# Zero-filled padding rows for the expert-sorted token buffer: staging tensor, tail copies and spare tiles

A Trainium2 kernel in raw Bass, reviewed for correctness before it was run.

## The reference

~~~python
import numpy as np
import jax
import jax.numpy as jnp
def _softmax(x, axis=-1):
    return jax.nn.softmax(x, axis=axis)
def _gelu(x):
    return jax.nn.gelu(x, approximate=True)
def _silu(x):
    return jax.nn.silu(x)
def _sigmoid(x):
    return jax.nn.sigmoid(x)
def _layernorm(x, axis=-1, eps=1e-5):
    m = jnp.mean(x, axis=axis, keepdims=True)
    v = jnp.var(x, axis=axis, keepdims=True)
    return (x - m) / jnp.sqrt(v + eps)
def _scatter_add(tgt, idx, src, axis=0):
    return tgt.at[idx].add(src)
def _segment_sum(src, seg, n):
    return jax.ops.segment_sum(src, seg, n)
kernel_name = 'mk_conv_attn_hybrid_d2_conv_nchw256_a6ef21'
def setup_inputs(seed: int = 0):
    np.random.seed(seed)
    _w = jnp.asarray
    def _rec_inputs():
        import jax
        import jax.numpy as jnp
        _gk = jax.random.key(seed)
        x = -0.0002928 + 1 * jax.random.normal(jax.random.fold_in(_gk, 1), (4, 256, 64, 64), jnp.float32)
        return x
    x = _rec_inputs()
    def _L0_conv_setup():
        import jax, jax.numpy as jnp
        import numpy as np
        K_SIZE = 3
        PAD = K_SIZE // 2
        EPS = 1e-05
        def _forward(x, Wq, bq, Wk, bk, Wv, bv, Wo, bo):
            B, C, H, W = x.shape
            mean = jnp.mean(x, axis=(2, 3), keepdims=True)
            var = jnp.var(x, axis=(2, 3), keepdims=True)
            xn = (x - mean) * jax.lax.rsqrt(var + EPS)
            p = jnp.pad(xn, ((0, 0), (0, 0), (PAD, PAD), (PAD, PAD)))
            p = jnp.transpose(p, (0, 2, 3, 1))
            xc = jnp.transpose(xn, (0, 2, 3, 1))
            scale = jnp.asarray(C, x.dtype) ** (-0.5)
            q = (xc @ Wq + bq) * scale
            kf = p @ Wk + bk
            vf = p @ Wv + bv
            Kw = jnp.stack([kf[:, dh:dh + H, dw:dw + W, :] for dh in range(K_SIZE) for dw in range(K_SIZE)], axis=3)
            Vw = jnp.stack([vf[:, dh:dh + H, dw:dw + W, :] for dh in range(K_SIZE) for dw in range(K_SIZE)], axis=3)
            logits = jnp.einsum('bhwc,bhwnc->bhwn', q, Kw)
            attn = jax.nn.softmax(logits, axis=-1)
            ctx = jnp.einsum('bhwn,bhwnc->bhwc', attn, Vw)
            out = ctx @ Wo + bo
            return jnp.transpose(out, (0, 3, 1, 2))
        key = jax.random.key(seed)
        ks = jax.random.split(key, 9)
        B, C, H, W = (4, 256, 64, 64)
        Cout = 256
        sc = 1.0 / np.sqrt(C)
        return {'x': jax.random.normal(ks[0], (B, C, H, W), dtype=jnp.float32), 'Wq': jax.random.normal(ks[1], (C, C), dtype=jnp.float32) * sc, 'bq': jax.random.normal(ks[2], (C,), dtype=jnp.float32) * 0.02, 'Wk': jax.random.normal(ks[3], (C, C), dtype=jnp.float32) * sc, 'bk': jax.random.normal(ks[4], (C,), dtype=jnp.float32) * 0.02, 'Wv': jax.random.normal(ks[5], (C, C), dtype=jnp.float32) * sc, 'bv': jax.random.normal(ks[6], (C,), dtype=jnp.float32) * 0.02, 'Wo': jax.random.normal(ks[7], (C, Cout), dtype=jnp.float32) * sc, 'bo': jax.random.normal(ks[8], (Cout,), dtype=jnp.float32) * 0.02}
    _L0_conv_all = _L0_conv_setup()
    _L0_conv_in = {k: v for k, v in _L0_conv_all.items() if k in ('Wq', 'bq', 'Wk', 'bk', 'Wv', 'bv', 'Wo', 'bo', )}
    del _L0_conv_all
    def _L1_attn_setup():
        import jax, jax.numpy as jnp
        import numpy as np
        ATTWSIZE = 64
        def _windowed_sum(v, w):
            cs = jnp.cumsum(v, axis=1)
            T = v.shape[1]
            shifted = jnp.pad(cs, ((0, 0), (w, 0), (0, 0)))[:, :T, :]
            return cs - shifted
        key = jax.random.key(seed)
        k1, k2, k3 = jax.random.split(key, 3)
        B, T, D, A = (32, 4096, 256, 128)
        x = jax.random.normal(k1, (B, T, D), dtype=jnp.float32)
        Wp = jax.random.normal(k2, (A, D), dtype=jnp.float32) / np.sqrt(D).astype(np.float32)
        bp = jnp.zeros((A,), dtype=jnp.float32)
        Wg = jax.random.normal(k3, (1, A), dtype=jnp.float32) / np.sqrt(A).astype(np.float32)
        return {'x': x, 'Wp': Wp, 'bp': bp, 'Wg': Wg}
    _L1_attn_all = _L1_attn_setup()
    _L1_attn_in = {k: v for k, v in _L1_attn_all.items() if k in ('Wp', 'bp', 'Wg', )}
    del _L1_attn_all
    def _L1_ffn_setup():
        import jax, jax.numpy as jnp
        import numpy as np
        NUM_EXPERTS = 8
        TOP_K = 2
        B, S, D = (8, 8192, 256)
        def _moe(tokens, router_w, w1, b1, w2, b2):
            N = tokens.shape[0]
            E = router_w.shape[0]
            logits = tokens.astype(jnp.float32) @ router_w.astype(jnp.float32).T
            probs = jax.nn.softmax(logits, axis=-1)
            rw, re = jax.lax.top_k(probs, TOP_K)
            if TOP_K > 1:
                rw = rw / jnp.maximum(rw.sum(-1, keepdims=True), 1e-12)
            rw = rw.astype(tokens.dtype)
            combine = jnp.zeros((N, E), tokens.dtype).at[jnp.arange(N)[:, None], re].set(rw)
            out = tokens
            for e in range(E):
                h = jax.nn.gelu(tokens @ w1[e] + b1[e], approximate=False)
                y = h @ w2[e] + b2[e]
                out = out + combine[:, e:e + 1] * y
            return out
        key = jax.random.key(seed)
        ks = jax.random.split(key, 4)
        scale = 1.0 / np.sqrt(D).astype(np.float32)
        return {'input_embeddings': jax.random.normal(ks[0], (B, S, D), jnp.float32), 'router_w': jax.random.normal(ks[1], (NUM_EXPERTS, D), jnp.float32) * scale, 'w1': jax.random.normal(ks[2], (NUM_EXPERTS, D, D), jnp.float32) * scale, 'b1': jnp.zeros((NUM_EXPERTS, D), jnp.float32), 'w2': jax.random.normal(ks[3], (NUM_EXPERTS, D, D), jnp.float32) * scale, 'b2': jnp.zeros((NUM_EXPERTS, D), jnp.float32)}
    _L1_ffn_all = _L1_ffn_setup()
    _L1_ffn_in = {k: v for k, v in _L1_ffn_all.items() if k in ('router_w', 'w1', 'b1', 'w2', 'b2', )}
    del _L1_ffn_all
    return {
        "x": x,
        "L0_conv_Wq": _L0_conv_in["Wq"],
        "L0_conv_bq": _L0_conv_in["bq"],
        "L0_conv_Wk": _L0_conv_in["Wk"],
        "L0_conv_bk": _L0_conv_in["bk"],
        "L0_conv_Wv": _L0_conv_in["Wv"],
        "L0_conv_bv": _L0_conv_in["bv"],
        "L0_conv_Wo": _L0_conv_in["Wo"],
        "L0_conv_bo": _L0_conv_in["bo"],
        "L1_attn_Wp": _L1_attn_in["Wp"],
        "L1_attn_bp": _L1_attn_in["bp"],
        "L1_attn_Wg": _L1_attn_in["Wg"],
        "L1_ffn_router_w": _L1_ffn_in["router_w"],
        "L1_ffn_w1": _L1_ffn_in["w1"],
        "L1_ffn_b1": _L1_ffn_in["b1"],
        "L1_ffn_w2": _L1_ffn_in["w2"],
        "L1_ffn_b2": _L1_ffn_in["b2"],
    }
def reference(x, L0_conv_Wq, L0_conv_bq, L0_conv_Wk, L0_conv_bk, L0_conv_Wv, L0_conv_bv, L0_conv_Wo, L0_conv_bo, L1_attn_Wp, L1_attn_bp, L1_attn_Wg, L1_ffn_router_w, L1_ffn_w1, L1_ffn_b1, L1_ffn_w2, L1_ffn_b2):
    import jax
    import jax.numpy as jnp
    def _L0_conv_ref(x, Wq, bq, Wk, bk, Wv, bv, Wo, bo):
        import jax, jax.numpy as jnp
        import numpy as np
        K_SIZE = 3
        PAD = K_SIZE // 2
        EPS = 1e-05
        def _forward(x, Wq, bq, Wk, bk, Wv, bv, Wo, bo):
            B, C, H, W = x.shape
            mean = jnp.mean(x, axis=(2, 3), keepdims=True)
            var = jnp.var(x, axis=(2, 3), keepdims=True)
            xn = (x - mean) * jax.lax.rsqrt(var + EPS)
            p = jnp.pad(xn, ((0, 0), (0, 0), (PAD, PAD), (PAD, PAD)))
            p = jnp.transpose(p, (0, 2, 3, 1))
            xc = jnp.transpose(xn, (0, 2, 3, 1))
            scale = jnp.asarray(C, x.dtype) ** (-0.5)
            q = (xc @ Wq + bq) * scale
            kf = p @ Wk + bk
            vf = p @ Wv + bv
            Kw = jnp.stack([kf[:, dh:dh + H, dw:dw + W, :] for dh in range(K_SIZE) for dw in range(K_SIZE)], axis=3)
            Vw = jnp.stack([vf[:, dh:dh + H, dw:dw + W, :] for dh in range(K_SIZE) for dw in range(K_SIZE)], axis=3)
            logits = jnp.einsum('bhwc,bhwnc->bhwn', q, Kw)
            attn = jax.nn.softmax(logits, axis=-1)
            ctx = jnp.einsum('bhwn,bhwnc->bhwc', attn, Vw)
            out = ctx @ Wo + bo
            return jnp.transpose(out, (0, 3, 1, 2))
        return _forward(x, Wq, bq, Wk, bk, Wv, bv, Wo, bo)
    def _L1_attn_ref(x, Wp, bp, Wg):
        import jax, jax.numpy as jnp
        import numpy as np
        ATTWSIZE = 64
        def _windowed_sum(v, w):
            cs = jnp.cumsum(v, axis=1)
            T = v.shape[1]
            shifted = jnp.pad(cs, ((0, 0), (w, 0), (0, 0)))[:, :T, :]
            return cs - shifted
        proj = jnp.tanh(jnp.einsum('btd,ad->bta', x, Wp) + bp)
        g = jax.nn.sigmoid(jnp.einsum('bta,oa->bto', proj, Wg))
        wx = g * x
        num = _windowed_sum(wx, ATTWSIZE)
        den = _windowed_sum(g, ATTWSIZE)
        return num / den
    def _L1_ffn_ref(input_embeddings, router_w, w1, b1, w2, b2):
        import jax, jax.numpy as jnp
        import numpy as np
        NUM_EXPERTS = 8
        TOP_K = 2
        B, S, D = (8, 8192, 256)
        def _moe(tokens, router_w, w1, b1, w2, b2):
            N = tokens.shape[0]
            E = router_w.shape[0]
            logits = tokens.astype(jnp.float32) @ router_w.astype(jnp.float32).T
            probs = jax.nn.softmax(logits, axis=-1)
            rw, re = jax.lax.top_k(probs, TOP_K)
            if TOP_K > 1:
                rw = rw / jnp.maximum(rw.sum(-1, keepdims=True), 1e-12)
            rw = rw.astype(tokens.dtype)
            combine = jnp.zeros((N, E), tokens.dtype).at[jnp.arange(N)[:, None], re].set(rw)
            out = tokens
            for e in range(E):
                h = jax.nn.gelu(tokens @ w1[e] + b1[e], approximate=False)
                y = h @ w2[e] + b2[e]
                out = out + combine[:, e:e + 1] * y
            return out
        b, s, d = input_embeddings.shape
        tokens = input_embeddings.reshape(b * s, d)
        return _moe(tokens, router_w, w1, b1, w2, b2).reshape(b, s, d)
    def _gn(v, G=32, eps=1e-5):
        B_, C_, H_, W_ = v.shape
        g = v.reshape(B_, G, C_ // G, H_, W_)
        m = jnp.mean(g, axis=(2, 3, 4), keepdims=True)
        s = jnp.var(g, axis=(2, 3, 4), keepdims=True)
        return ((g - m) / jnp.sqrt(s + eps)).reshape(v.shape)
    def _ln_c(v, eps=1e-6):
        m = jnp.mean(v, axis=1, keepdims=True)
        s = jnp.var(v, axis=1, keepdims=True)
        return (v - m) / jnp.sqrt(s + eps)
    def _ln_t(v, eps=1e-5):
        m = jnp.mean(v, axis=-1, keepdims=True)
        s = jnp.var(v, axis=-1, keepdims=True)
        return (v - m) / jnp.sqrt(s + eps)
    def _to_tokens(v):
        B_, C_, H_, W_ = v.shape
        return v.reshape(B_, C_, H_ * W_).transpose(0, 2, 1)
    def _from_tokens(t, like):
        B_, C_, H_, W_ = like.shape
        return t.transpose(0, 2, 1).reshape(B_, C_, H_, W_)
    x = x + _L0_conv_ref(_gn(x), L0_conv_Wq, L0_conv_bq, L0_conv_Wk, L0_conv_bk, L0_conv_Wv, L0_conv_bv, L0_conv_Wo, L0_conv_bo)
    t = _to_tokens(x)
    t = t + _L1_attn_ref(_ln_t(t), L1_attn_Wp, L1_attn_bp, L1_attn_Wg)
    t = t + _L1_ffn_ref(_ln_t(t), L1_ffn_router_w, L1_ffn_w1, L1_ffn_b1, L1_ffn_w2, L1_ffn_b2)
    x = _from_tokens(t, x)
    return x
_drawn_inputs = setup_inputs
def setup_inputs(seed=0):
    import zlib
    import numpy as np
    out = dict(_drawn_inputs(seed))
    spreads = {'L1_attn_bp': (0.0, 2.0), 'L1_ffn_b1': (0.0, 0.333), 'L1_ffn_b2': (0.0, 0.1)}
    factors = {'L0_conv_bq': 4.208, 'L0_conv_bk': 64.0}
    for name, (base, spread) in spreads.items():
        noise = np.random.default_rng([zlib.crc32(name.encode()), seed]).standard_normal(out[name].shape)
        drawn = base * np.exp(spread * noise) if base else spread * noise
        out[name] = jnp.asarray(drawn.astype(out[name].dtype))
    for name, factor in factors.items():
        out[name] = (out[name] * factor).astype(out[name].dtype)
    return out
~~~

## The kernel before

This version produced NaN or inf:

~~~text
NonfiniteError: sent has 27136 nan elements, 20.54263565891473%
~~~

Parts that the change does not touch are left out, as marked.

~~~python
import concourse.bass as bass
from concourse import mybir
from contextlib import ExitStack
LAG = {"N": -2, "A": -1, "V": -1, "B": 0, "C": 1, "D": 2, "E": 3, "S": 4}
EVERY = {}
def stage_runs(stage, at, blocks):
    return 0 <= at < blocks and at % EVERY.get(stage, 1) == 0
def stage_count(stage, at, blocks):
    return -(-min(max(at, 0), blocks) // EVERY.get(stage, 1))
class Iteration:
    def __init__(self, base, off, blocks):
        self.base, self.off, self.blocks = base, off, blocks
    def runs(self, stage):
        if self.base is not None:
            return True
        return stage_runs(stage, self.off - LAG[stage], self.blocks)
    def block(self, stage):
        at = self.off - LAG[stage]
        return at if self.base is None else self.base * 2 + at
    def pair(self, stage, back=0):
        at = (self.off - LAG[stage] - back) // 2
        return at if self.base is None else self.base + at
    def parity(self, stage):
        return (self.off - LAG[stage]) % 2
    def before(self):
        return Iteration(self.base, self.off - 1, self.blocks)
    def after(self):
        return Iteration(self.base, self.off + 1, self.blocks)
class Signal:
    def __init__(self, sem, order):
        self.sem, self.order = sem, order.split()
    def count(self, it, event):
# ... lines 33 to 40 left out
        for e in self.order:
            lag = LAG[e[0]]
            if it.base is None:
                n += stage_count(e[0], it.off - lag, it.blocks)
            else:
                n += it.off - lag
                slope += 2
        return n if it.base is None else it.base * slope + n
# ... lines 49 to 55 left out
def hybrid(nc, x, wqT, wkT, wvT, wo, bq, bk, bv, bo, wpT, bp, wg, rwT, w1, b1, w2, b2, out):
# ... lines 57 to 61 left out
    ALU = mybir.AluOpType
    ACT = mybir.ActivationFunctionType
    AX = mybir.AxisListType
    P = 128
    NI, C, H, W = x.shape
    CC = C // P
    HW = H * W
    NT = NI * HW
    ROWS = 8
    BT = ROWS * W
    KT = BT // P
    IB = H // ROWS
    NB = NI * IB
    PW = W + 2
    NBR = 4 * PW
    REAL = 4 * W
    VC = KT + 1
    EVERY["V"] = IB
    A = wpT.shape[1]
    E = rwT.shape[1]
    WIN = 64
    SCALE = float(C) ** -0.5
    EPS, TOKEN_EPS = 1e-5, 1e-5
    FAR = 1e30
    CAP = NT + BT
    NJ = 2 * NT // BT + E
    NJ += NJ % 2
    SPARE = NJ - 2 * NT // BT
    ROOM = E * CAP + SPARE * BT
    xv = x.rearrange("i (c p) h w -> p c i (h w)", p=P)
    ov = out.rearrange("i (c p) h w -> p c i (h w)", p=P)
    ctx = ExitStack()
    with ctx:
        def sb(name, shape, dt=f32):
            return ctx.enter_context(nc.sbuf_tensor(name, shape, dt))
        def sem(name):
            return ctx.enter_context(nc.semaphore(name))
        def sig(name, order):
            return Signal(sem(name), order)
        residual_v = nc.dram_tensor("residual", [NB, P, KT * C], f32).ap()
        sent = nc.dram_tensor("sent", [ROOM, C + 2], f32).ap()
        answers = nc.dram_tensor("answers", [2 * NT + 2 * (E + SPARE) * BT, C], f32).ap()
        ident = sb("ident", [P, P])
        group = sb("group", [P, P])
        ones = sb("ones", [P, P])
        onesb = sb("onesb", [P, P], bf16)
        earlier = sb("earlier", [P, P], bf16)
        far2 = sb("far2", [P, NBR])
        edge = sb("edge", [P, 1])
        halves = sb("halves", [P, 2, 4])
        expert_ids = sb("expert_ids", [P, E])
        wqk2 = sb("wqk2", [P, 2, CC, C], f32r)
        wvo2 = sb("wvo2", [P, 2, CC, C + 2], f32r)
        rw_s = sb("rw_s", [P, CC, E])
        band_cur = sb("band_cur", [P, P], f32r)
        band_prev = sb("band_prev", [P, P], f32r)
        r_bias = sb("r_bias", [P, CC, 1])
        q_const = sb("q_const", [P, 1])
        o_bias = sb("o_bias", [P, CC, 1])
        wp_s = sb("wp_s", [P, CC, A])
        bp_s = sb("bp_s", [P, 1])
        wg_s = sb("wg_s", [P, 1])
        tab = sb("tab", [P, 6, CC, NB])
        w1_s = sb("w1_s", [P, E, CC, C], f32r)
        w2_s = sb("w2_s", [P, E, CC, C], f32r)
        rT = sb("rT", [P, 2, 2, CC, BT], f32r)
        band = sb("band", [P, 2, 2, CC, (ROWS + 2) * W], f32r)
        blank = sb("blank", [P, 1, C])
        b2_all = sb("b2_all", [P, E, C])
        b1_all = sb("b1_all", [P, E, CC])
        places = sb("places", [P, NB * KT])
        XROWS = 3
# ... lines 134 to 136 left out
        row_i = sb("row_i", [P, NJ], i32)
        tail_i = sb("tail_i", [P, E], i32)
        tail_id = sb("tail_id", [P, E + SPARE, KT, 2])
        mix = sb("mix", [P, NB * KT, 2])
        base = sb("base", [P, 1, E])
        base0 = sb("base0", [P, 1, E])
        m_bank = [ctx.enter_context(nc.psum_tensor(f"m_bank{i}", [P, 512], f32)) for i in range(4)]
        s_bank = [ctx.enter_context(nc.psum_tensor(f"s_bank{i}", [P, 512], f32)) for i in range(2)]
        t_bank = ctx.enter_context(nc.psum_tensor("t_bank", [P, 512], f32))
        o_bank = ctx.enter_context(nc.psum_tensor("o_bank", [P, 512], f32))
        prep = ExitStack()
        def pb(name, shape, dt=f32):
            return prep.enter_context(nc.sbuf_tensor(name, shape, dt))
# ... lines 150 to 163 left out
        XR = 8
# ... lines 165 to 187 left out
        def load_rows(eng, blk):
            img, row, slot = blk // IB, blk % IB, blk % XROWS
            for at, n, r in ((W, BT, row * ROWS), (0, W, (row * ROWS + H - 1) % H),
                             (W + BT, W, (row * ROWS + ROWS) % H)):
                src = xv[:, :, bass.ds(img, 1), bass.ds(r * W, n)]
                eng.dma_start(raw[:, slot, :, at:at + n], src).then_inc(x_in[slot], 16)
        with nc.Block() as block:
            @block.sync
            def _(eng):
# ... lines 197 to 205 left out
                if NI > 1:
                    with eng.Fori(1, NI) as img:
                        for i in range(XR):
                            eng.wait_ge(x_done[i], img)
                            eng.dma_start(xs[:, i, :, :],
                                          xv[:, :, bass.ds(img, 1), i * BT:(i + 1) * BT])\
                               .then_inc(x_seen[i], 16)
                for blk in range(XROWS):
# ... lines 214 to 343 left out
            def _(eng):
# ... lines 345 to 347 left out
                eng.wait_ge(w_in, 16 * 12)
                eng.tensor_copy(bqb[:, :, :], bq_s[:, :, :].broadcast_to([P, CC, P])).then_inc(dve_const, 1)
                for i in range(XR):
                    eng.wait_ge(x_seen[i], 16)
# ... lines 352 to 354 left out
                if NI > 1:
                    with eng.Fori(1, NI) as img:
                        for i in range(XR):
                            eng.wait_ge(x_seen[i], img * 16 + 16)
                            for c in range(CC):
                                last = eng.bn_stats(stats[:, c, bass.ds(img * IB + i, 1), :], xs[:, i, c, :])
                            last.then_inc(x_done[i], 1)
                eng.wait_ge(x_done[XR - 1], NI)
# ... lines 363 to 389 left out
                for c in range(CC):
                    for kind in range(3):
                        for half, src in ((0, s_all), (1, b_all)):
                            last = eng.tensor_copy(
                                tab[:, 2 * kind + half, c, :].rearrange("p (i b) -> p i b", b=IB),
                                src[:, c, :].unsqueeze(2).broadcast_to([P, NI, IB]))
                last.then_inc(d0, 1)
                eng.wait_ge(d0, 12)
# ... lines 398 to 409 left out
                eng.wait_ge(folded, 3)
                eng.tensor_scalar(base[:, 0, :], base0[:, 0, :], float(CAP), None, ALU.mult).then_inc(prepared, 1)
        prep.close()
        loop1 = ExitStack()
        def lb(name, shape, dt=f32):
            return loop1.enter_context(nc.sbuf_tensor(name, shape, dt))
# ... lines 416 to 427 left out
        TT = 4
# ... lines 429 to 449 left out
        p12 = lb("p12", [P, KT, 2])
        psum2 = lb("psum2", [P, KT, 1])
        idf = lb("idf", [P, KT, 2])
        hot = lb("hot", [P, 2, KT, E])
        chosen = lb("chosen", [P, KT, E], bf16)
        where = lb("where", [P, KT, E])
        prod = lb("prod", [P, 2, KT, E])
        slotf = lb("slotf", [P, 2, KT])
        slot_s = lb("slot_s", [P, 2, 2, KT], i32)
        jvec = lb("jvec", [P, NJ])
        count = lb("count", [P, E])
        counti = lb("counti", [P, E], i32)
        tiles_of = lb("tiles_of", [P, E])
        upto = lb("upto", [P, E, E])
        ends = lb("ends", [P, E])
        past = lb("past", [P, NJ, E])
        hop = lb("hop", [P, E])
        hops = lb("hops", [P, NJ, E])
        row_f = lb("row_f", [P, NJ])
        tables = sem("tables")
        split = sem("split")
        split_h = sem("split_h")
        w_late = sem("w_late")
        tails = sem("tails")
        zeroed = sem("zeroed")
        tailed = sem("tailed")
        jiota = sem("jiota")
        JOBS = ("BX01 VV0 AV1 AR0 AR1 Dtr01 Epos Dtr23 Ctr01 Ctr23 Drouter Cproj AV4 Cgate AV2 AV3 Cwin0 "
                "Cwin1 Cwin2 BX23 Cwin3").split()
        bank_of = {job: i % 4 for i, job in enumerate(j for j in JOBS if j != "VV0")}
        bank_of["VV0"] = bank_of["AV1"]
        orders = [" ".join(j for j in JOBS if bank_of[j] == i) for i in range(4)]
        full = [sig(f"full{i}", orders[i]) for i in range(4)]
        taken = [sig(f"taken{i}", orders[i]) for i in range(4)]
        s_full = [sig(f"s_full{i}", f"BS{i} BS{i + 2}") for i in range(2)]
        s_taken = [sig(f"s_taken{i}", f"BS{i} BS{i + 2}") for i in range(2)]
        tiles = lambda s: " ".join(f"{s}{k}" for k in range(KT))
        at_full = sig("at_full", tiles("BAT"))
        at_taken = sig("at_taken", tiles("BAT"))
        o_full = sig("o_full", tiles("BAV"))
        t_ready = sig("t_ready", tiles("Bt"))
        exp_ready = sig("exp_ready", tiles("BE"))
        qb_ready = sig("qb_ready", "Aqs Aqb")
        rden_ready = sig("rden_ready", tiles("Brd"))
        ln1_step = sig("ln1_step", "Cst1 Cag1 Cve1 Cms1")
        ln2_step = sig("ln2_step", "Dve2 Dtn Cst2 Cag2")
        xn1_ready = sig("xn1_ready", "Cxn1")
        root = sig("root", "Drs2 Crs1")
        gate_step = sig("gate_step", "Cg1 Cg")
# ... lines 499 to 518 left out
        def iterations(eng, body):
            for off in range(-2, NB + 4):
                body(Iteration(None, off, NB))
        def value_slot(blk, j):
            if j == 0 and blk % IB:
                blk, j = blk - 1, VC - 1
            return blk % 2 * VC + j
        def column(ap, at):
            return ap[:, at:at + 1] if isinstance(at, int) else ap[:, bass.ds(at, 1)]
        flat = "p a b -> p (a b)"
        w1l, w2l = w1_s, w2_s
        w1h = rT[:, :, :, :, :].rearrange("p a h c t -> p (a h c t)")\
            .rearrange("p (e c n) -> p e c n", e=E, c=CC)
        w2h = band[:, :, :, :, :].rearrange("p a h c t -> p (a h c t)")[:, 0:E * CC * C]\
            .rearrange("p (e c n) -> p e c n", e=E, c=CC)
        def upper_parts(eng, e):
            eng.activation(w1h[:, e, :, :].rearrange(flat), w1_s[:, e, :, :].rearrange(flat).bitcast(f32), ACT.Copy)
            eng.activation(w2h[:, e, :, :].rearrange(flat), w2_s[:, e, :, :].rearrange(flat).bitcast(f32), ACT.Copy)\
               .then_inc(split_h, 1)
        def lower_parts(eng, e):
            eng.wait_ge(split_h, e + 1)
            eng.tensor_tensor(w1l[:, e, :, :], w1_s[:, e, :, :].bitcast(f32), w1h[:, e, :, :].bitcast(f32),
                              ALU.subtract)
            eng.tensor_tensor(w2l[:, e, :, :], w2_s[:, e, :, :].bitcast(f32), w2h[:, e, :, :].bitcast(f32),
                              ALU.subtract).then_inc(split, 1)
        def fill_rows(eng, row, number):
            rows = sent[bass.ds(row, BT), :].rearrange("(p k) c -> p k c", k=KT)
            eng.dma_start(rows[:, :, C:C + 2], tail_id[:, number, :, :]).then_inc(tails, 16)
        with nc.Block() as block:
            @block.sync
            def _(eng):
                eng.wait_ge(prepared, 1)
                def body(it):
                    two = it.before().before()
                    if two.runs("N") and two.block("N") + XROWS < NB:
                        main_ready.wait(eng, two, "Nmain")
                        halo_ready.wait(eng, two, "Nhalo")
                        xb_ready.wait(eng, it.before(), "Axb")
                        load_rows(eng, two.block("N") + XROWS)
                    if it.base is None and it.off == 0:
                        for dst, src in ((w1_s, w1), (w2_s, w2)):
                            for c in range(CC):
                                eng.dma_start(dst[:, :, c, :].bitcast(f32),
                                              src[:, c * P:(c + 1) * P, :].rearrange("e p n -> p e n"))\
                                   .then_inc(w_experts, 16)
                        eng.dma_start(b2_all[:, :, :].rearrange("p e c -> p (e c)"),
                                      b2.rearrange("e c -> (e c)").partition_broadcast(P)).then_inc(w_late, 16)
                        eng.dma_start(b1_all[:, :, :], b1).then_inc(w_late, 16)
                    if it.base is None and it.off == 3:
                        eng.wait_ge(zeroed, 2)
                        eng.wait_ge(tailed, 1)
                        for i in range(SPARE):
                            fill_rows(eng, E * CAP + i * BT, E + i)
                    prior = it.before()
                    if prior.runs("D"):
                        blk = prior.block("D")
                        sum_ready.wait(eng, prior, "DR")
                        eng.dma_start(residual_v[bass.ds(blk, 1), :, :], tt[:, blk % TT, :, :].rearrange(flat))\
                           .then_inc(sum_out[blk % TT], 16)
                iterations(eng, body)
                eng.wait_ge(tables, 1)
                for e in range(E // 2):
                    fill_rows(eng, eng.value_load(tail_i[0:1, e:e + 1], min_val=0, max_val=E * CAP), e)
                for i in range(TT):
                    eng.wait_ge(sum_out[i], 16 * (NB // TT))
                eng.wait_ge(w_late, 32)
            @block.tensor
            def _(eng):
                eng.wait_ge(prepared, 1)
                eng.wait_ge(cleared, 5)
                def begin(it, job):
                    taken[bank_of[job]].wait_before(eng, it, job)
                    return m_bank[bank_of[job]]
                def end(last, job):
                    last.then_inc(full[bank_of[job]].sem, 1)
                def moved(it, job):
                    taken[bank_of[job]].wait(eng, it, job)
                def exact(dst, lhs, rhs):
                    passes = [(c, i, j) for c in range(CC) for i, j in ((0, 0), (0, 1), (1, 0))]
                    for n, (c, i, j) in enumerate(passes):
                        last = eng.matmul(dst, lhs(i, c), rhs(j, c), start=(n == 0), stop=(n == len(passes) - 1))
                    return last
                def logits(it, k):
                    par = it.parity("B")
                    if k == 0:
                        moved(it.before(), "AR0")
                        moved(it.before(), "AR1")
# ... lines 606 to 770 left out
            def _(eng):
# ... lines 772 to 853 left out
                def body(it):
# ... lines 855 to 895 left out
                    if a:
                        value_taken(it, 4)
                    if c:
                        gated_upper(it, 0)
                        gated_upper(it, 1)
                        gated_upper(it, 2)
                        gated_upper(it, 3)
                    if a:
                        value_taken(it, 2)
                        value_taken(it, 3)
                    if b:
                        x_taken(it, 2)
                    if a:
                        x_biased(it)
                    if b:
                        take_at(it, 3)
                    if it.off == NB:
                        eng.wait_ge(w_experts, 16 * 2 * CC)
                        s_full[1].wait(eng, it.before(), "BS3")
                    if NB <= it.off < NB + 2:
                        for x in range((it.off - NB) * (E // 2), (it.off - NB + 1) * (E // 2)):
                            upper_parts(eng, x)
                iterations(eng, body)
                eng.wait_ge(tables, 1)
                for e in range(E // 2, E):
                    fill_rows(eng, eng.value_load(tail_i[0:1, e:e + 1], min_val=0, max_val=E * CAP), e)
            @block.vector
            def _(eng):
                eng.wait_ge(prepared, 1)
                eng.memset(xn1[:, :, :], 0.0).then_inc(cleared, 1)
                eng.memset(tail_id[:, :, :, :], 0.0).then_inc(zeroed, 1)
                eng.memset(blank[:, :, :], 0.0).then_inc(zeroed, 1)
                eng.wait_ge(cleared, 1)
                for i in range(2):
                    eng.tensor_copy(sm[:, i, REAL:NBR], far2[:, REAL:NBR]).then_inc(cleared, 1)
                eng.wait_ge(cleared, 3)
                eng.memset(xn1[:, :, C:C + 1], 1.0).then_inc(cleared, 1)
                eng.memset(besti[:, :, :].rearrange(flat), 0).then_inc(cleared, 1)
                def done(sgn, last):
                    last.then_inc(sgn.sem, 1)
                def step(it, sgn, event, last):
                    last.then_inc(sgn.sem, 1)
                    sgn.wait(eng, it, event)
                def statistics(it, n):
                    blk = it.block("C" if n == 0 else "C")
                    for k in range(KT):
                        last = eng.bn_stats(bn6[:, n, k, :], tt[:, blk % TT, k, :])
                    last.then_inc((ln1_step, ln2_step)[n].sem, 1)
                def aggregates(it, n):
                    ln = (ln1_step, ln2_step)[n]
# ... lines 946 to 971 left out
                def query_bias(it):
                    at_ = it.after()
                    for i in range(2):
                        s_taken[i].wait(eng, at_.before(), f"BS{i + 2}")
                    for j in range(1, VC):
                        taken[bank_of[f"AV{j}"]].wait(eng, at_.before(), f"AV{j}")
                    taken[bank_of["VV0"]].wait(eng, at_.before(), "VV0")
                    first, second = (value_slot(it.block("A"), j) for j in range(2))
                    eng.tensor_scalar(qb[0:W, 0:1], vv[W:P, first, C:C + 1], q_const[0:W, :], None, ALU.add)
# ... lines 981 to 1036 left out
                def windowed(it, k):
                    i = bank_of[f"Cwin{k}"]
                    row = tt[:, it.block("C") % TT, k, :]
                    wden_ready.wait(eng, it, f"Cwd{k}")
                    eng.scalar_tensor_tensor(row, m_bank[i][:, 0:C], wden[:, k:k + 1], row, ALU.mult, ALU.add)\
                       .then_inc(taken[i].sem, 1)
                def opened(it):
# ... lines 1044 to 1048 left out
                def best_of(it):
# ... lines 1050 to 1061 left out
                    done(route, eng.tensor_tensor(down[:, :, :], best[:, :, :],
                                                  best[:, :, 0:1].broadcast_to([P, KT, 8]), ALU.subtract))
                def choices(it):
                    route.wait(eng, it.before(), "Dbesti")
                    step(it, route, "Eidf", eng.tensor_copy(idf[:, :, :], besti[:, :, 0:2]))
                    for j in range(2):
                        last = eng.tensor_tensor(hot[:, j, :, :],
                                                 expert_ids[:, :].unsqueeze(1).broadcast_to([P, KT, E]),
                                                 idf[:, :, j:j + 1].broadcast_to([P, KT, E]), ALU.is_equal)
                    step(it, route, "Ehot", last)
                    done(route, eng.tensor_tensor(chosen[:, :, :], hot[:, 0, :, :], hot[:, 1, :, :], ALU.add))
                def placed(it):
                    i = bank_of["Epos"]
                    full[i].wait(eng, it, "Epos")
                    step(it, route, "Ewhere", eng.tensor_tensor(where[:, :, :],
                                                  m_bank[i][:, 0:KT * E].rearrange("p (a b) -> p a b", b=E),
                                                  base[:, :, :].broadcast_to([P, KT, E]), ALU.add))
                    eng.tensor_tensor(base[:, 0, :], base[:, 0, :], m_bank[i][:, KT * E:KT * E + E],
                                      ALU.add).then_inc(route.sem, 1)
                    route.wait(eng, it, "Ebase")
                    eng.sem_inc(taken[i].sem, 1)
                def sending(it):
# ... lines 1084 to 1094 left out
                    done(route, eng.tensor_tensor(p12[:, :, :], e8[:, :, 0:2],
                                                  zsum[:, :, :].broadcast_to([P, KT, 2]), ALU.mult))
                    if blk >= 2:
                        eng.wait_ge(scattered[pe], it.pair("E") * (32 * KT))
                    route.wait(eng, it, "Eslotf")
                    eng.tensor_copy(tn[:, pe, :, C], places[:, bass.ds(blk * KT, KT)])
                    eng.tensor_copy(tn[:, pe, :, C + 1], idf[:, :, 0])
                    done(route, eng.tensor_copy(slot_s[:, pe, :, :], slotf[:, :, :]))
# ... lines 1103 to 1192 left out
                def follow(ins):
                    n[0] += 1
                    ins.then_inc(tables, 1)
                    eng.wait_ge(tables, n[0])
                follow(eng.tensor_copy(tail_i[:, :], base[:, 0, :]))
                follow(eng.scalar_tensor_tensor(count[:, :], base0[:, 0, :], -float(CAP), base[:, 0, :],
                                              ALU.mult, ALU.add))
                follow(eng.tensor_scalar(count[:, :], count[:, :], float(BT - 1), None, ALU.add))
# ... lines 1201 to 1203 left out
                follow(eng.tensor_copy(tiles_of[:, :], counti[:, :]))
                follow(eng.tensor_tensor(upto[:, :, :], expert_ids[:, :].unsqueeze(2).broadcast_to([P, E, E]),
                                       expert_ids[:, :].unsqueeze(1).broadcast_to([P, E, E]), ALU.is_ge))
                follow(eng.tensor_tensor(upto[:, :, :], upto[:, :, :],
                                       tiles_of[:, :].unsqueeze(1).broadcast_to([P, E, E]), ALU.mult))
                follow(eng.reduce_sum(ends[:, :], upto[:, :, :], AX.X))
                eng.wait_ge(jiota, 1)
                follow(eng.tensor_tensor(past[:, :, :], jvec[:, :].unsqueeze(2).broadcast_to([P, NJ, E]),
                                       ends[:, :].unsqueeze(1).broadcast_to([P, NJ, E]), ALU.is_ge))
                follow(eng.tensor_scalar(hop[:, :], tiles_of[:, :], -float(BT), float(CAP), ALU.mult, ALU.add))
                follow(eng.tensor_tensor(hops[:, :, :], past[:, :, :],
                                       hop[:, :].unsqueeze(1).broadcast_to([P, NJ, E]), ALU.mult))
                eng.reduce_sum(expert_f[:, :], past[:, :, :], AX.X)
                follow(eng.reduce_sum(row_f[:, :], hops[:, :, :], AX.X))
# ... lines 1218 to 1224 left out
            def _(eng):
# ... lines 1226 to 1229 left out
                eng.wait_ge(zeroed, 2)
                eng.iota(tail_id[:, :, :, 0], pattern=[[2 * BT, E + SPARE], [2, KT]], base=2 * NT,
                         channel_multiplier=2 * KT, allow_small_or_imprecise_dtypes=True).then_inc(tailed, 1)
                def power(it, n):
# ... lines 1234 to 1236 left out
                def send(it, k0, k1):
# ... lines 1238 to 1240 left out
                    for k in range(k0, k1):
                        for j in range(2):
                            eng.indirect_dma_start(
                                sent, bass.IndirectOffsetOnAxis(slot_s[:, par, j, k:k + 1], 0),
                                tn[:, par, k, :], None).then_inc(scattered[par], 16)
                def summed(it):
                    rows = tt[:, it.block("D") % TT, :, :]
                    ln2_step.wait(eng, it, "Dtn")
                    eng.tensor_tensor(rows, rows, tn[:, it.parity("D"), :, 0:C], ALU.add).then_inc(sum_ready.sem, 1)
                def halo_rows(it):
                    blk = it.block("N")
# ... lines 1252 to 1256 left out
                    alone(eng, *waits)
                    for kind, at_ in ((0, 0), (2, W + BT)):
                        for cc in range(CC):
                            last = eng.tensor_scalar(
                                normed[:, cc, at_:at_ + W], raw[:, slot, cc, at_:at_ + W],
                                column(tab[:, 2 + kind, cc, :], blk),
                                column(tab[:, 3 + kind, cc, :], blk),
# ... lines 1264 to 1292 left out
        def eb(name, shape, dt=f32):
            return loop2.enter_context(nc.sbuf_tensor(name, shape, dt))
        XIN = 3
        YB = 3
# ... lines 1297 to 1311 left out
        xl_ready = [sig(f"xl_ready{i}", f"Xl{i}") for i in range(2)]
        h_full = [sig(f"h_full{i}", f"Hf{i}") for i in range(2)]
        hid_ready = [sig(f"hid_ready{i}", f"Hg{i}") for i in range(2)]
        hh_ready = [sig(f"hh_ready{i}", f"Hh{i}") for i in range(2)]
        hl_ready = [sig(f"hl_ready{i}", f"Hl{i}") for i in range(2)]
        y_full = [sig(f"y_full{i}", f"Yf{i}") for i in range(2)]
        y_taken = [sig(f"y_taken{i}", f"Yt{i}") for i in range(2)]
        w_ready = sig("w_ready", "Hw")
        dest_ready = sig("dest_ready", "Xd")
        dest_int = sig("dest_int", "Yd")
        rows_in = [sem(f"rows_in{i}") for i in range(XIN)]
        rows_out = [sem(f"rows_out{i}") for i in range(YB)]
        xT_bank, h_bank, y_bank = m_bank[0:2], m_bank[2:4], s_bank
        def tiles_loop(eng, n, body):
            for off in range(-3, n + 2):
                body(Iteration(None, off, n))
        def entry(eng, table, at, top):
            src = table[0:1, at:at + 1] if isinstance(at, int) else table[0:1, bass.ds(at, 1)]
            return eng.value_load(src, min_val=0, max_val=top)
        def rows_of(dram, row):
            return dram[bass.ds(row, BT), :].rearrange("(p k) c -> p (k c)", k=KT)
        with nc.Block() as block:
            @block.sync
            def _(eng):
                eng.wait_ge(tails, 16 * (E + SPARE))
                def body(it):
                    if it.runs("L"):
                        slot = it.block("L") % XIN
                        row = entry(eng, row_i, it.block("L"), ROOM - BT)
                        user = it.before().before()
                        if user.runs("X"):
                            alone(eng, (dest_ready.sem, dest_ready.count(user, "Xd")))
                        xT_full[0].wait(eng, user, "Xt0")
                        xT_full[1].wait(eng, user, "Xt1")
                        eng.dma_start(xin[:, slot, :, :].rearrange(flat), rows_of(sent, row))\
                           .then_inc(rows_in[slot], 16)
                tiles_loop(eng, NJ, body)
            @block.gpsimd
            def _(eng):
                def body(it):
                    if it.runs("Y"):
                        slot = it.block("Y") % YB
                        alone(eng, (dest_int.sem, dest_int.count(it, "Yd")),
                              *((y.sem, y.count(it, f"Yt{i}")) for i, y in enumerate(y_taken)))
                        for k in range(KT):
                            eng.indirect_dma_start(
                                answers, bass.IndirectOffsetOnAxis(dest_i[:, slot, k:k + 1], 0),
                                yy[:, slot, k, :], None).then_inc(rows_out[slot], 16)
                tiles_loop(eng, NJ, body)
# ... lines 1361 to 1363 left out
            def _(eng):
# ... lines 1365 to 1389 left out
                def second(it, half, e):
# ... lines 1391 to 1395 left out
                    for k in range(2):
                        ts = slice((2 * half + k) * P, (2 * half + k + 1) * P)
                        n = 0
                        for f in range(CC):
                            for hx, w in ((hh, w2h), (hh, w2l), (hl, w2h)):
                                rhs = w[:, bass.ds(e, 1), f, :].rearrange("p e c -> p (e c)")
                                last = eng.matmul(y_bank[half][:, k * C:(k + 1) * C], hx[:, par, f, ts], rhs,
                                                  start=(n == 0), stop=(n == 3 * CC - 1))
# ... lines 1404 to 1418 left out
            def _(eng):
                eng.wait_ge(split, E)
                def body(it):
                    after = it.after()
                    if after.runs("H"):
# ... lines 1424 to 1426 left out
                        eng.activation(w1hs[:, par, :, :].rearrange(flat),
                                       w1h[:, bass.ds(e, 1), :, :].rearrange("p e a b -> p (e a b)"), ACT.Copy)
                        eng.activation(w1ls[:, par, :, :].rearrange(flat),
                                       w1l[:, bass.ds(e, 1), :, :].rearrange("p e a b -> p (e a b)"), ACT.Copy)
                        eng.activation(b1s[:, par, :], b1_all[:, bass.ds(e, 1), :].rearrange("p e a -> p (e a)"),
                                       ACT.Copy).then_inc(w_ready.sem, 1)
                    if it.runs("H"):
# ... lines 1434 to 1452 left out
            def _(eng):
                def body(it):
# ... lines 1455 to 1460 left out
                    if it.runs("X"):
                        par, at_ = it.parity("X"), it.block("X")
                        slot = at_ % XIN
                        eng.wait_ge(rows_in[slot], at_ // XIN * 16 + 16)
                        dest_int.wait(eng, it.before(), "Yd")
                        eng.scalar_tensor_tensor(dest[:, at_ % 4, :], xin[:, slot, :, C + 1], column(expert_f, at_),
                                                 xin[:, slot, :, C], ALU.not_equal, ALU.add)\
                           .then_inc(dest_ready.sem, 1)
# ... lines 1469 to 1478 left out
                    if it.runs("Y"):
# ... lines 1480 to 1483 left out
                        for half in range(2):
                            y_full[half].wait(eng, it, f"Yf{half}")
                            eng.tensor_tensor(yy[:, slot, 2 * half:2 * half + 2, :],
                                              y_bank[half][:, :].rearrange("p (k c) -> p k c", k=2),
                                              b2_all[:, bass.ds(e, 1), :].broadcast_to([P, 2, C]),
                                              ALU.add).then_inc(y_taken[half].sem, 1)
                tiles_loop(eng, NJ, body)
# ... lines 1491 to 1493 left out
        def cb(name, shape, dt=f32):
            return loop3.enter_context(nc.sbuf_tensor(name, shape, dt))
# ... lines 1496 to 1509 left out
        with nc.Block() as block:
            @block.sync
            def _(eng):
                def body(it):
                    if it.runs("G"):
                        par = it.parity("G")
                        if it.before().runs("K"):
                            alone(eng, (part_ready.sem, part_ready.count(it.before(), "Kp")),
                                  (tot_ready.sem, tot_ready.count(it.before(), "Kt")))
                        at_ = it.block("G")
                        eng.dma_start(got[:, par, :, :, :].rearrange("p k j c -> p (k j c)"),
                                      answers[bass.ds(at_ * (2 * BT), 2 * BT), :].rearrange(
                                          "(p n) c -> p (n c)", p=P)).then_inc(got_in[par], 16)
                        eng.dma_start(res[:, par, :, :].rearrange(flat),
                                      residual_v[bass.ds(it.block("G"), 1), :, :]).then_inc(res_in[par], 16)
                tiles_loop(eng, NB, body)
            @block.vector
            def _(eng):
                def body(it):
                    if it.runs("K"):
                        par, at_ = it.parity("K"), it.block("K") * KT
                        tot_ready.wait(eng, it.before(), "Kt")
                        share_ready.wait(eng, it.before(), "Ks")
                        eng.tensor_copy(share[:, :, :], mix[:, bass.ds(at_, KT), :]).then_inc(share_ready.sem, 1)
                        share_ready.wait(eng, it, "Ks")
                        eng.wait_ge(res_in[par], it.pair("K") * 16 + 16)
# ... lines 1536 to 1582 left out
_INS = ["x", "wqT", "wkT", "wvT", "wo", "bq", "bk", "bv", "bo", "wpT", "bp", "wg", "rwT", "w1", "b1", "w2", "b2"]
def kernel(x, L0_conv_Wq, L0_conv_bq, L0_conv_Wk, L0_conv_bk, L0_conv_Wv, L0_conv_bv, L0_conv_Wo, L0_conv_bo,
# ... lines 1585 to 1601 left out
    for name in _INS:
        a = np.ascontiguousarray(given[name])
        arrays[f"in_{name}"] = a
        args[name] = nc.dram_tensor(f"in_{name}", a.shape, mybir.dt.from_np(a.dtype), kind="ExternalInput").ap()
    shape = arrays["in_x"].shape
    args["out"] = nc.dram_tensor("out_x", shape, mybir.dt.float32, kind="ExternalOutput").ap()
# ... lines 1608 to 1611 left out
~~~

## The change

Every expert's run of tokens in `sent` ends in a partly filled tile, and up to eight whole tiles are spare. Their rows must hold finite data and a harmless destination. The change builds one complete block of padding rows per expert in a new DRAM tensor `blanks` (zeros plus tail ids) during the first loop, and writes the spare tiles of `sent` directly in the same way. Once the counts are known, each tail needs only one contiguous DRAM-to-DRAM copy to its dynamic row, shared between the sync and scalar queues.

~~~diff
--- before.py
+++ after.py
@@ -99,8 +99,9 @@
         def sig(name, order):
             return Signal(sem(name), order)
         residual_v = nc.dram_tensor("residual", [NB, P, KT * C], f32).ap()
         sent = nc.dram_tensor("sent", [ROOM, C + 2], f32).ap()
+        blanks = nc.dram_tensor("blanks", [E * BT, C + 2], f32).ap()
         answers = nc.dram_tensor("answers", [2 * NT + 2 * (E + SPARE) * BT, C], f32).ap()
         ident = sb("ident", [P, P])
         group = sb("group", [P, P])
         ones = sb("ones", [P, P])
@@ -470,8 +471,10 @@
         split = sem("split")
         split_h = sem("split_h")
         w_late = sem("w_late")
         tails = sem("tails")
+        spares = sem("spares")
+        blanked = sem("blanked")
         zeroed = sem("zeroed")
         tailed = sem("tailed")
         jiota = sem("jiota")
         JOBS = ("BX01 VV0 AV1 AR0 AR1 Dtr01 Epos Dtr23 Ctr01 Ctr23 Drouter Cproj AV4 Cgate AV2 AV3 Cwin0 "
@@ -540,11 +543,16 @@
             eng.tensor_tensor(w1l[:, e, :, :], w1_s[:, e, :, :].bitcast(f32), w1h[:, e, :, :].bitcast(f32),
                               ALU.subtract)
             eng.tensor_tensor(w2l[:, e, :, :], w2_s[:, e, :, :].bitcast(f32), w2h[:, e, :, :].bitcast(f32),
                               ALU.subtract).then_inc(split, 1)
-        def fill_rows(eng, row, number):
-            rows = sent[bass.ds(row, BT), :].rearrange("(p k) c -> p k c", k=KT)
-            eng.dma_start(rows[:, :, C:C + 2], tail_id[:, number, :, :]).then_inc(tails, 16)
+        def blank_rows(eng, rows, number, landed):
+            to = rows.rearrange("(p k) c -> p k c", k=KT)
+            eng.dma_start(to[:, :, 0:C], blank[:, :, :].broadcast_to([P, KT, C])).then_inc(landed, 16)
+            eng.dma_start(to[:, :, C:C + 2], tail_id[:, number, :, :]).then_inc(landed, 16)
+        def fill_tail(eng, e):
+            row = eng.value_load(tail_i[0:1, e:e + 1], min_val=0, max_val=E * CAP)
+            eng.dma_start(sent[bass.ds(row, BT), :].rearrange("(p k) c -> p (k c)", k=KT),
+                          blanks[e * BT:(e + 1) * BT, :].rearrange("(p k) c -> p (k c)", k=KT)).then_inc(tails, 16)
         with nc.Block() as block:
             @block.sync
             def _(eng):
                 eng.wait_ge(prepared, 1)
@@ -566,20 +574,25 @@
                         eng.dma_start(b1_all[:, :, :], b1).then_inc(w_late, 16)
                     if it.base is None and it.off == 3:
                         eng.wait_ge(zeroed, 2)
                         eng.wait_ge(tailed, 1)
-                        for i in range(SPARE):
-                            fill_rows(eng, E * CAP + i * BT, E + i)
+                    e = it.off - 3
+                    if 0 <= e < E:
+                        blank_rows(eng, blanks[e * BT:(e + 1) * BT, :], e, blanked)
+                    if 0 <= e - E < SPARE:
+                        at_ = E * CAP + (e - E) * BT
+                        blank_rows(eng, sent[at_:at_ + BT, :], e, spares)
                     prior = it.before()
                     if prior.runs("D"):
                         blk = prior.block("D")
                         sum_ready.wait(eng, prior, "DR")
                         eng.dma_start(residual_v[bass.ds(blk, 1), :, :], tt[:, blk % TT, :, :].rearrange(flat))\
                            .then_inc(sum_out[blk % TT], 16)
                 iterations(eng, body)
                 eng.wait_ge(tables, 1)
+                eng.wait_ge(blanked, 32 * E)
                 for e in range(E // 2):
-                    fill_rows(eng, eng.value_load(tail_i[0:1, e:e + 1], min_val=0, max_val=E * CAP), e)
+                    fill_tail(eng, e)
                 for i in range(TT):
                     eng.wait_ge(sum_out[i], 16 * (NB // TT))
                 eng.wait_ge(w_late, 32)
             @block.tensor
@@ -916,10 +929,11 @@
                         for x in range((it.off - NB) * (E // 2), (it.off - NB + 1) * (E // 2)):
                             upper_parts(eng, x)
                 iterations(eng, body)
                 eng.wait_ge(tables, 1)
+                eng.wait_ge(blanked, 32 * E)
                 for e in range(E // 2, E):
-                    fill_rows(eng, eng.value_load(tail_i[0:1, e:e + 1], min_val=0, max_val=E * CAP), e)
+                    fill_tail(eng, e)
             @block.vector
             def _(eng):
                 eng.wait_ge(prepared, 1)
                 eng.memset(xn1[:, :, :], 0.0).then_inc(cleared, 1)
@@ -1332,9 +1346,10 @@
             return dram[bass.ds(row, BT), :].rearrange("(p k) c -> p (k c)", k=KT)
         with nc.Block() as block:
             @block.sync
             def _(eng):
-                eng.wait_ge(tails, 16 * (E + SPARE))
+                eng.wait_ge(spares, 32 * SPARE)
+                eng.wait_ge(tails, 16 * E)
                 def body(it):
                     if it.runs("L"):
                         slot = it.block("L") % XIN
                         row = entry(eng, row_i, it.block("L"), ROOM - BT)
~~~

## The check

The check is the build for the chip, then a run in the instruction-level simulator with its race detector on. The run must end, and the outputs must be finite and agree with the reference within bounds. The ways it can end:

A. it passes
B. a data race: two accesses to the same memory (SBUF, PSUM or DRAM) that nothing orders, a PSUM bank conflict among them
C. a semaphore race: a wait that different increments can meet, or an increment or clear that is not ordered with a wait and can change what the wait sees
D. deadlock or hang: instructions wait on each other for ever, whether the build finds the cycle, the simulator stops, or the run times out
E. NaN or inf turns up in an output or on the way
F. wrong values: finite, but they differ from the reference by more than the check allows
G. a read of memory that was never written or still holds another tile's data, or an access out of bounds
H. the build refuses the kernel: no space, an operand or instruction that the hardware rules do not allow, or a check of the builder such as low-precision accumulation
I. the chip stops the program with an error

## The review, before the run

**Cause of the earlier NaN.** A tile read of `sent` covers 512 × 258 = 132096 elements. The reported 27136 is 20.54% of that and equals 106 × 256. So 106 tail rows had ids but no data, because `fill_rows` wrote only columns `C:C+2`. The new code must write all 258 columns of every padding row.

**Coverage.** NT = 16384, BT = 512, E = 8, CAP = 16896, NJ = 72, SPARE = 8, ROOM = 139264.
- `blank_rows` writes `to[:, :, 0:C]` and `to[:, :, C:C+2]`, so all 258 columns of 512 rows are written.
- `iterations` runs off from -2 to 35. `0 <= e < E` holds for off 3..10 and `0 <= e - E < SPARE` for off 11..18, so every block is issued exactly once.
- `number` reaches 15, inside `tail_id`'s E + SPARE = 16.

**Sources of the padding.** `blank` and `tail_id` are zeroed by vector with two increments of `zeroed`. Gpsimd's iota waits for both and raises `tailed`. Sync waits `zeroed` 2 and `tailed` 1 at off 3, ahead of the first `blank_rows` in the same body. Both tiles come from `sb`, so they outlive `loop1`. The source `blank[:, :, :].broadcast_to([P, KT, C])` has step 0 in a non-partition dimension; the Trainium skill's DMA page allows a repeated source. The destination names each element once.

**`blanks`, write to read.** Eight blocks × two DMAs × 16 = 256 = `32 * E`. Sync and scalar both run `eng.wait_ge(blanked, 32 * E)` before `fill_tail`. The wait is for the full total, so no partial completion can satisfy it. Scalar no longer reads `tail_id` directly.

**Tail rows.** `tail_i` is the first `follow`, so `wait_ge(tables, 1)` covers it. The copy starts at e·CAP + count_e, just past the last scattered row. It ends at or below (e+1)·CAP, because count_e ≤ 16384 and CAP − 512 = 16384. It therefore meets neither the scattered rows, the next expert's run nor the spare area. Both sides use `(p k) c -> p (k c)`, so the layouts agree. The largest permitted row, E·CAP, plus BT still fits in ROOM.

**Loop 2 read.** Sync waits `spares` at `32 * SPARE` = 256, from 8 × 2 × 16. It waits `tails` at `16 * E` = 128, four copies from each of two queues. Sync issues the `xin` loads from `sent`, so the waits sit on the reading engine. Moving the spares to their own semaphore leaves no wait that mixed increments could meet early.

**Destinations.** Ids are 32768 + 1024n + 8p + 2k, at most 49150. Adding the `not_equal` bit gives at most 49151, and `answers` has 49152 rows. Rows from 32768 up are never read by loop 3. Spare tiles read are numbered up to 71 − 64 = 7, the last one filled.

**Numerics.** Zero rows give GELU of `b1` and a finite output, written to discarded rows. Real tokens are untouched.

**Deadlock and space.** The waits that the padding DMAs themselves need (`zeroed`, `tailed`) depend only on start-up work. The waits on `blanked` added after the loop depend on DMAs issued by off 10. No SBUF is added, only two semaphores and about 4.2 MB of DRAM. The locals `e` and `at_` in `body` shadow nothing needed.

**Doubtful places.**
- The two DMAs of `blank_rows` are unordered and interleave in DRAM by columns. They are byte-disjoint, so only a detector working on bounding ranges would object.
- Spare writes and tail copies are unordered against some of the indirect scatters into `sent`. The rows differ, and the earlier version had the same relation and got as far as reading `sent`.
- `fill_tail` is a DRAM-to-DRAM copy with a register-held destination. Both sides are plain 128 × 1032 patterns, with no cast.

Least trust goes to loop 2 beyond the first partly filled tile. The earlier run stopped there, so the spare tiles' expert index (a sum of `past` equal to 8) relies on left-out lines to be clamped.

Chances: A 0.79, B 0.06, C 0.02, D 0.02, E 0.02, F 0.04, G 0.02, H 0.02, I 0.01.

Forecast: A

## The result

The version passed the check. It also gave the right result on a Trainium2 chip.

## Why

**What the earlier run decides.** With `fill_rows` writing only `rows[:, :, C:C + 2]`, the run stopped on 27136 NaN elements in `sent`. That number is 106 × 256, and 27136 is 20.54% of 512 × 258. This fits one tile read in which 106 padding rows had ids but no data columns. The new version writes the missing columns and passes, so the full-width write is what the kernel lacked.

**Every column is written.** `blank_rows` issues two DMAs, one into `to[:, :, 0:C]` and one into `to[:, :, C:C + 2]`. Together they cover 258 columns of 512 rows. The guards `0 <= e < E` and `0 <= e - E < SPARE` select off 3 to 10 and off 11 to 18, all inside the range -2 to 35. Each of the 16 blocks is therefore written exactly once.

**Sources before blocks.** Sync passes `eng.wait_ge(zeroed, 2)` and `eng.wait_ge(tailed, 1)` at off 3, just ahead of the first `blank_rows`. The iota behind `tailed` itself follows the memset of `tail_id`. If the first block were issued at off 2, no wait on `zeroed` or `tailed` would stand ahead of its DMAs, and their order after the vector and gpsimd writes would rest on other waits, such as sync's on `halo_ready`, whose producing lines are left out (not run).

**Blocks before tail copies.** Each of the eight staging blocks adds 32 to `blanked`, 256 in all. Both copying queues run `eng.wait_ge(blanked, 32 * E)`. Scalar has its own wait too: its wait on `tables` follows vector work and does not itself count sync's DMAs into `blanks`.

**Tail copies land on free rows.** `tail_i` is a copy of `base` after the last block, and the first `follow` raises `tables` to 1. Expert e's copy starts at e·16896 + count and covers 512 rows. A count of at most 16384 keeps its end at or below (e+1)·16896. The allowance `CAP = NT + BT` is what makes this safe: with `CAP = NT`, a sufficiently full expert's tail would run into the next expert's rows (not run). Rounding up to whole tiles needs at most 511 padding rows, so 512 are enough.

**Layout survives the copy.** Source and destination both use `"(p k) c -> p (k c)"`, and the blocks were laid out with `(p k)` as well. Row r of block n thus keeps the id 32768 + 1024n + 2r. The largest id is 49150. The `not_equal` term adds at most one, and `answers` has 49152 rows. Different experts use different n, so no two padding rows share a destination.

**Loop 2 reads after both kinds of padding.** Sync, which issues the loads of `sent`, waits `eng.wait_ge(spares, 32 * SPARE)` and `eng.wait_ge(tails, 16 * E)`. The issued totals are 8 × 32 = 256 and 8 × 16 = 128. Both waits ask for the full total, so no partial set of completions can meet them. Keeping the old `16 * (E + SPARE)` on a shared semaphore would have asked for 256 out of 384, which the spare tiles' DMAs alone could meet while tail copies are unfinished (not run).

**Not settled.** The lines that order the indirect scatters before loop 2 are left out, and so are those that bound the expert index of spare tiles. The pass shows that they work, not how. Nothing shown tells whether staging through `blanks` was needed, as against writing full rows from SBUF straight to each tail.

## On a chip

This version also gave the right result on a Trainium2 chip, but one good run does not show every timing. A point a simulator pass may leave open is the 8-byte id pieces that `blank_rows` writes next to data from another DMA in flight: the Trainium skill's page "DMA: Bandwidth & Descriptors" says transfers below 512 B make the SDMA read, modify and write, without saying over what span. That the simulator does not model this is an assumption that rests on nothing shown.

## The review in hindsight

The forecast was right. The step that decided it was reading the old failure as numbers: "27136 is 20.54% of that and equals 106 × 256", which tied the NaN to whole data rows and gave the requirement that "the new code must write all 258 columns of every padding row". The trip counts for off 3 to 18 and the semaphore totals 256, 256 and 128 then closed the change.

The three doubtful places, among them the column-interleaved DMAs and the DRAM-to-DRAM copy to a register-held row, were named with reasons and did no harm in these runs. The place of least trust, the expert index of spare tiles, depended on left-out lines, and the pass closed it.

One real gap is small: the review called the two DMAs of `blank_rows` "byte-disjoint" and considered only the race detector. It did not weigh the 8-byte pieces against the sub-512-byte read-modify-write on the chip.

## What to carry to other kernels

When a padded or sorted buffer is read in whole tiles, check that every column of every padding row is written, not only the control columns; the earlier run failed on exactly the columns left out. Divide a reported NaN count by the widths of the parts of a row (here the 256 data columns; the full 258 does not divide it) for a hint at which part is missing. When a fill is split into stages, recount each semaphore's total, and check that every queue which reads the staged data is ordered behind a wait for that full total, its own or one passed on to it, since the Trainium skill's DMA page names the completion semaphore as the ordering an author has and says that sharing an engine or queue is no substitute.
